# A change to a kernel

A Trainium2 kernel in raw Bass. Each change is traced through the code before it is run; then its result is given, and at the end why.

## The inputs

From the reference program:

~~~python
kernel_name = 'mk_cond_seq_d2_seqx_r8_6b625c'
~~~

The reference program's inputs, by name, type and shape:

~~~text
x: float32 [16, 128, 144]
cond_1152: float32 [16, 144]
L0_cond_Wq: float32 [144, 144]
L0_cond_Wk: float32 [144, 144]
L0_cond_Wv: float32 [144, 144]
L0_cond_Wp: float32 [144, 144]
L0_cond_bp: float32 [144]
L0_cond_W1: float32 [144, 576]
L0_cond_b1: float32 [576]
L0_cond_W2: float32 [576, 144]
L0_cond_b2: float32 [144]
L0_cond_Wa: float32 [144, 864]
L0_cond_ba: float32 [864]
L1_cond_W_qkv: float32 [144, 432]
L1_cond_b_qkv: float32 [432]
L1_cond_W_proj: float32 [144, 144]
L1_cond_b_proj: float32 [144]
L1_cond_W_fc1: float32 [144, 576]
L1_cond_b_fc1: float32 [576]
L1_cond_W_fc2: float32 [576, 144]
L1_cond_b_fc2: float32 [144]
L1_cond_W_ada: float32 [144, 864]
L1_cond_b_ada: float32 [864]
~~~

## The kernel

This version passes the check below. Parts that the changes do not touch are left out, as marked.

~~~python
from contextlib import ExitStack
import concourse.bass as bass
from concourse import mybir
F32 = mybir.dt.float32
F16 = mybir.dt.float16
BF16 = mybir.dt.bfloat16
ALU = mybir.AluOpType
ACT = mybir.ActivationFunctionType
AX_X = mybir.AxisListType.X
B, T, D = 16, 128, 144
H = 16
HD = D // H
FF = 4 * D
EPS = 1e-6
PAIRS = B // 4
TOK = 2 * T
NJ, NG = 4, 4
SLOT = 128 // NJ
# ... lines 19 to 24 stand in the diff
QK, VC = 2 * NG * 128, D
WCOLS = QK + VC + FF
WS = 16.0
HALF = D // 2
FCH = (FF + 127) // 128
# ... lines 30 to 37 stand in the diff
    return pair * per_pair + k
def wait(eng, sem, value):
    if not (isinstance(value, int) and value <= 0):
        eng.wait_ge(sem, value)
def two_layer_kernel(nc, x, c_rep, w_cat, w_proj, w_fc2, w_ada, wmask, qkmask, batch_sel, out):
    ctx = ExitStack()
    with ctx:
        def sb(name, shape, dt):
            return ctx.enter_context(nc.sbuf_tensor(name, shape, dt))
        def sem(name):
            return ctx.enter_context(nc.semaphore(name))
# ... lines 49 to 51 left out
        ident16 = sb("ident16", [128, 128], F16)
        identb = sb("identb", [128, 128], BF16)
        causal = sb("causal", [128, NG, 128], BF16)
# ... lines 55 to 57 left out
        qkmask_sb = sb("qkmask_sb", [128, 2], F32)
        c_sb = sb("c_sb", [HALF + 1, 2, MREP], F32)
        sc_sb = sb("sc_sb", [HALF + 1, 2, MREP], F32)
        w_raw = sb("w_raw", [KR, CH, WCOLS], F32)
        w_t = sb("w_t", [KR, WCOLS], F16)
        w16 = [sb(f"w16_{l}", [KR, CH, WCOLS], F16) for l in range(2)]
        wp_sb = [sb(f"wp_sb{l}", [HALF + 1, 2, D], F32) for l in range(2)]
        w2_sb = [sb(f"w2_sb{l}", [128, FCH, D], F32) for l in range(2)]
        wa_sb = [sb(f"wa_sb{l}", [HALF + 1, 2, MOD], F32) for l in range(2)]
# ... lines 67 to 69 left out
        x_in = [sb(f"x_in{l}", [128, 2, D], F32) for l in range(2)]
        x_mid = [sb(f"x_mid{l}", [128, 2, D], F32) for l in range(2)]
        x_next = [sb(f"x_next{l}", [128, 2, D], F32) for l in range(2)]
        x_fin = [sb(f"x_fin{l}", [128, 2, D], F32) for l in range(2)]
        gated = [sb(f"gated{l}", [128, 2, D], F32) for l in range(2)]
# ... lines 75 to 80 left out
        ln_t = [sb(f"ln_t{l}", [128, 2, D], F32) for l in range(2)]
        ln_h = [sb(f"ln_h{l}", [128, 2, D], F32) for l in range(2)]
        h_cat = [sb(f"h_cat{l}", [128, 2, CAT], F16) for l in range(2)]
        hT = [sb(f"hT{l}", [KR, CH, TOK], F16) for l in range(2)]
        v_aug = [sb(f"v_aug{l}", [128, 2, H, HD + 1], F32) for l in range(2)]
        qk_lo = [sb(f"qk_lo{l}", [128, 4, 2 * TOK], F16) for l in range(2)]
        qkT = [sb(f"qkT{l}", [128, 2 * NG, TOK], F16) for l in range(2)]
# ... lines 88 to 94 stand in the diff
        onT = [sb(f"onT{l}", [HALF + 1, 2, 2, 128], F32) for l in range(2)]
        ffT = [sb(f"ffT{l}", [128, FCH, TOK], F32) for l in range(2)]
        ps = [ctx.enter_context(nc.psum_tensor(f"ps{l}", [128, 4, 512], F32)) for l in range(2)]
        const_in, sel_in, c_in = sem("const_in"), sem("sel_in"), sem("c_in")
        wraw_in = per_layer(sem, "wraw_in")
        wa_in, wp_in = per_layer(sem, "wa_in"), per_layer(sem, "wp_in")
# ... lines 101 to 108 left out
        mod_ps = per_layer(sem, "mod_ps")
# ... lines 110 to 116 left out
        hi_done = per_layer(sem, "hi_done")
        hcat_ok = per_layer(sem, "hcat_ok")
        hT_ps = per_layer(sem, "hT_ps")
        hT_sb = per_layer(sem, "hT_sb")
        v_ps, v_sb = per_layer(sem, "v_ps"), per_layer(sem, "v_sb")
        qk_ps = per_layer(sem, "qk_ps")
        qk_hi = per_layer(sem, "qk_hi")
        qk_ok = per_layer(sem, "qk_ok")
        s_ps = per_layer(sem, "s_ps")
        mx_ok = per_layer(sem, "mx_ok")
        mneg_ok = per_layer(sem, "mneg_ok")
        mT_ps, mT_sb = per_layer(sem, "mT_ps"), per_layer(sem, "mT_sb")
        m_moved = [[sem(f"m_moved{l}{b}") for b in range(2)] for l in range(2)]
        st_ps = per_layer(sem, "st_ps")
        exp_ok = per_layer(sem, "exp_ok")
        cut_begun = per_layer(sem, "cut_begun")
        cut_ok = per_layer(sem, "cut_ok")
        av_ps = per_layer(sem, "av_ps")
        o_sb = per_layer(sem, "o_sb")
        on_ps = per_layer(sem, "on_ps")
        rden_ok = per_layer(sem, "rden_ok")
        on_ok = per_layer(sem, "on_ok")
        onT_ps, onT_sb = per_layer(sem, "onT_ps"), per_layer(sem, "onT_sb")
        pj_ps = per_layer(sem, "pj_ps")
        gated_ok = per_layer(sem, "gated_ok")
        xmid_ok = per_layer(sem, "xmid_ok")
        f_ps, f_sb = per_layer(sem, "f_ps"), per_layer(sem, "f_sb")
# ... lines 144 to 166 stand in the diff
            sp.dma_start(wmask_sb[:, :], wmask).then_inc(const_in, 16)
            sp.dma_start(qkmask_sb[:, :], qkmask).then_inc(const_in, 16)
            sp.dma_start(selc[:, :], batch_sel).then_inc(sel_in, 16)
            for st in range(2):
                sp.sem_inc(y_stored[st], 16)
            for l in range(2):
                sp.dma_start(wa_sb[l][:, :, :], w_ada[l]).then_inc(wa_in[l], 16)
                if l == 1:
                    sp.wait_ge(w_ok[0], CH)
# ... lines 176 to 188 stand in the diff
            turns(sp, step)
            for st in range(2):
                sp.wait_ge(y_stored[st], at(PAIRS, 16, 16))
        @block.gpsimd
        def _(pool):
            nc.gpsimd.memset(ident[:, :], 0.0).then_inc(zeroed, 1)
            nc.gpsimd.memset(causal[:, :, :], 0.0).then_inc(zeroed, 1)
            nc.gpsimd.memset(minus_half[:, :], -0.5).then_inc(zeroed, 1)
            nc.gpsimd.memset(eps_sb[:, :], EPS).then_inc(zeroed, 1)
            pool.wait_ge(zeroed, 4)
            nc.gpsimd.affine_select(out=ident[:, :], in_=ident[:, :], compare_op=ALU.not_equal, fill=1.0,
# ... lines 200 to 224 stand in the diff
        def _(act):
            act.wait_ge(c_in, 16)
            act.wait_ge(ones_ok, 1)
            nc.scalar.activation(sc_sb[0:HALF, :, :], c_sb[0:HALF, :, :], ACT.Silu).then_inc(silu_ok, 1)
            act.wait_ge(ident_ok, 2)
            nc.scalar.copy(ident16[:, :], ident[:, :]).then_inc(consts_ok, 1)
            nc.scalar.copy(identb[:, :], ident[:, :]).then_inc(consts_ok, 1)
            act.wait_ge(const_in, 32)
            for l in range(2):
                act.wait_ge(ada_ps[l], 1)
                nc.scalar.copy(mod_f[l][:, :].rearrange("p (a n) -> p a n", a=2),
                               ps[l][0:MREP, 0:2, 0:MOD // 2]).then_inc(ada_sb[l], 1)
                act.wait_ge(wraw_in[l], 16)
                for k in range(CH):
                    if CH * l + k > 0:
# ... lines 240 to 248 stand in the diff
                        wait(act, f_ps[st], at(turn, 3, 0))
                    else:
                        act.wait_ge(qk_ps[st], at(turn, 4, 4))
                        act.wait_ge(v_ps[st], at(turn, 1, 1))
# ... lines 253 to 309 stand in the diff
            nc.vector.memset(sc_sb[:, :, :], 1.0).then_inc(ones_ok, 1)
            for l in range(2):
                nc.vector.memset(h_cat[l][:, :, 3 * D:CAT], 1.0).then_inc(ones_ok, 1)
                nc.vector.memset(v_aug[l][:, :, :, HD], 1.0).then_inc(ones_ok, 1)
                nc.vector.memset(o_nat[l][:, :, :, HALF], 1.0).then_inc(ones_ok, 1)
                nc.vector.memset(ffT[l][64:128, FCH - 1, :], 1.0).then_inc(ones_ok, 1)
# ... lines 316 to 318 left out
            def modulation(l):
                f, r, p = mod_f[l], mod_r, mod_b[l]
                if l == 1:
                    dve.wait_ge(mod_ok[0], 1)
                dve.wait_ge(ada_sb[l], 1)
                scales = f[:, :].rearrange("p (a s n) -> p a s n", a=2, s=3)[:, :, 1, :]
                nc.vector.tensor_scalar(scales, scales, 1.0, None, ALU.add).then_inc(ada_one[l], 1)
                dve.wait_ge(ada_one[l], 1)
                nc.vector.tensor_copy(p[:, :], f[:, :]).then_inc(ada_split[l], 1)
                dve.wait_ge(ada_split[l], 1)
                for q in (32, 64):
                    nc.vector.tensor_tensor(r[q:q + 32, :], f[q:q + 32, :], p[q:q + 32, :],
                                            ALU.subtract).then_inc(ada_split[l], 1)
                dve.wait_ge(ada_split[l], 3)
                for q in (32, 64):
                    nc.vector.tensor_copy(p[q:q + 32, :], r[q:q + 32, :]).then_inc(ada_split[l], 1)
                dve.wait_ge(ada_split[l], 5)
                nc.vector.tensor_tensor(f[64:96, :], r[64:96, :], p[64:96, :],
                                        ALU.subtract).then_inc(ada_split[l], 1)
                dve.wait_ge(ada_split[l], 6)
                nc.vector.tensor_copy(p[64:96, :], f[64:96, :]).then_inc(mod_ok[l], 1)
            for l in range(2):
                modulation(l)
                for k in range(CH):
# ... lines 343 to 349 stand in the diff
                dve.sem_inc(aggr_begun[st], 1)
                for b in range(2):
                    nc.vector.bn_aggr(out=mv[st][:, b, :], in_=stats[st][:, b, :]).then_inc(mv_done[st], 1)
                dve.wait_ge(mv_done[st], at(turn, 4, 2 * n + 2))
                dve.wait_ge(mod_ps[st], at(turn, 2, n + 1))
                for b in range(2):
# ... lines 356 to 372 stand in the diff
                nc.vector.tensor_copy(gated[st][:, :, :],
                                      ps[st][:, 1, 0:2 * D].rearrange("p (b d) -> p b d", b=2)).then_inc(gated_ok[st], 1)
                dve.wait_ge(gated_ok[st], at(turn, 4, 2 * n + 1))
                nc.vector.tensor_tensor(gated[st][:, :, :], ps[st][:, 0, 0:2 * D].rearrange("p (b d) -> p b d", b=2),
# ... lines 377 to 411 stand in the diff
                    dve.wait_ge(rden_ok[st], at(turn, 2, b + 1))
                    wait(dve, onT_ps[st], at(turn, 2, 0))
                    for c in range(2):
                        hs = slice(c * H // 2, (c + 1) * H // 2)
                        nc.vector.tensor_tensor(
# ... lines 417 to 428 stand in the diff
                    else:
                        dve.wait_ge(y_stored[st], at(it, 16, 16))
                        residual(st, turn, 1, x_mid[st], x_fin[st], xout_ok[st])
            turns(dve, step)
        @block.tensor
        def _(pe):
            pe.wait_ge(silu_ok, 1)
            for l in range(2):
                pe.wait_ge(wa_in[l], 16)
                for n in range(2):
                    for c in range(2):
                        last = nc.tensor.matmul(ps[l][0:MREP, n, 0:MOD // 2], sc_sb[:, c, :],
                                                wa_sb[l][:, c, n * MOD // 2:(n + 1) * MOD // 2],
                                                start=(c == 0), stop=(c == 1))
                last.then_inc(ada_ps[l], 1)
# ... lines 444 to 446 left out
            def modulation(layer, st, it, at_b, cols):
                for b in range(2):
                    n = cols.stop - cols.start
                    last = nc.tensor.matmul(at_b(b), sel[:, bass.ds(first_row(st, it) + b, 1), :].rearrange("p a t -> p (a t)"),
                                            mod_b[layer][:, cols], start=True, stop=True)
                return last
            def transpose_h(st, bank):
                dst = ps[st][0:KR, bank, :].bitcast(F16).rearrange("p (c t) -> p c t", c=CH)
                for b in range(2):
                    for c in range(CH):
                        last = nc.tensor.transpose(dst[:, c, b * T:(b + 1) * T],
                                                   h_cat[st][:, b, c * KR:(c + 1) * KR], ident16[:, :])
                return last
            def stacked(out, layer, st, cols):
                for c in range(CH):
                    last = nc.tensor.matmul(out, w16[layer][:, c, cols], hT[st][:, c, :], start=(c == 0), stop=(c == CH - 1))
                return last
            def q_and_k(layer, st, gp):
                for n in range(2):
                    g = 2 * gp + n
# ... lines 467 to 506 stand in the diff
            def by_query(st, b):
                for g in range(NG):
                    last = nc.tensor.transpose(ps[st][:, 3 - b, g * 128:(g + 1) * 128], oT[st][:, g, :], ident[:, :])
                last.then_inc(on_ps[st], 1)
            def by_channel(st, b):
                for c in range(2):
# ... lines 513 to 532 stand in the diff
                        for c in range(CH):
# ... lines 534 to 620 stand in the diff
                    for b in range(2):
                        for m in range(FCH):
                            rows = 128 if m < FCH - 1 else FLAST + 1
                            last = nc.tensor.matmul(ps[st][:, 0, b * D:(b + 1) * D], ffT[st][0:rows, m, b * T:(b + 1) * T],
                                                    w2_sb[layer][0:rows, m, :], start=(m == 0), stop=(m == FCH - 1))
                    last.then_inc(y_ps[st], 1)
            turns(pe, step)
def _layout(inputs):
    import numpy as np
    f = {k: np.asarray(v) for k, v in inputs.items()}
    def slots(w, third):
        w = w.reshape(-1, NG, NJ, HD)
        o = np.zeros((w.shape[0], NG, NJ, SLOT), w.dtype)
        for p in range(3):
            o[..., p * HD:(p + 1) * HD] = w
        o[..., MROW] = third
        return o.reshape(w.shape[0], -1)
    def cat(wq, wk, wv, w1, bq, bk, bv, b1):
# ... lines 639 to 641 left out
        rows = np.concatenate([w, w, w, hi, lo, np.zeros((CAT - 3 * D - 2, WCOLS), w.dtype)], axis=0)
        return np.ascontiguousarray(rows.reshape(CH, KR, WCOLS).transpose(1, 0, 2))
    def halves(w, bias):
        o = np.zeros((HALF + 1, 2, w.shape[1]), w.dtype)
        o[:HALF] = w.reshape(2, HALF, -1).transpose(1, 0, 2)
        o[HALF, 0] = bias
        return o
    def hidden(w, bias):
        o = np.zeros((FCH * 128, w.shape[1]), w.dtype)
        o[:FF] = w
        o[FF] = bias
        return np.ascontiguousarray(o.reshape(FCH, 128, -1).transpose(1, 0, 2))
    z = np.zeros(D, np.float32)
# ... lines 655 to 661 left out
    a["w_fc2_0"] = hidden(f["L0_cond_W2"], f["L0_cond_b2"])
    a["w_fc2_1"] = hidden(f["L1_cond_W_fc2"], f["L1_cond_b_fc2"])
# ... lines 664 to 666 left out
    c_rep = np.zeros((HALF + 1, 2, MREP), c.dtype)
    for p in range(3):
        c_rep[:HALF, :, 32 * p:32 * p + B] = c.T.reshape(2, HALF, B).transpose(1, 0, 2)
    a["c_rep"] = c_rep
    r = np.arange(CAT).reshape(CH, KR).T
    low = ((r >= D) & (r < 2 * D)) | (r == 3 * D + 1)
    a["wmask"] = np.ascontiguousarray(np.where(low, WS, 0.0).astype(np.float32))
    slot = np.arange(128) % SLOT
    q_low = (slot >= 2 * HD) & (slot < 3 * HD)
    k_low = (slot >= HD) & (slot < 2 * HD)
    a["qkmask"] = np.stack([np.where(q_low, 1 / WS, 0.0), np.where(k_low, 1 / WS, 0.0)], axis=1).astype(np.float32)
    a["batch_sel"] = (np.arange(MREP)[:, None] % 32 == np.arange(B)[None]).astype(np.float32)
    return a
def kernel(**inputs):
# ... lines 681 to 687 left out
    out = nc.dram_tensor("out_dram", (B, T, D), F32, kind="ExternalOutput").ap()
# ... lines 689 to 693 left out
~~~

## The check

Each version is built for the chip and then run in the instruction-level simulator with its race detector on. The run must end, and the outputs must be finite and agree with the reference within bounds. A version can fail by a data race, a semaphore race, a deadlock, NaN or inf, wrong values, a read of memory that it has not written, or a refusal by the build. The simulator fills memory that was never written with NaN and refuses most reads of bytes that still belong to an earlier tile.

## Change 1, to the kernel above

~~~diff
--- before.py
+++ after.py
@@ -19,6 +19,8 @@
 PARTS = 3 * HD
 MROW = PARTS
 MS = 64.0
+UNITS = 2 * NJ
+NPROB = 4
 CH = 4
 KR = 109
 CAT = CH * KR
@@ -30,8 +32,18 @@
 FLAST = FF - 128 * (FCH - 1)
 MOD = 6 * D
 MREP = 96
-STEPS = 19
-LAG = 9
+WAY = ([("norm_stats", 0, 0.0), ("norm_rows", 0, 2.0), ("norm_parts", 0, 3.0), ("turn_h", 0, 4.2), ("v", 0, 6.0)]
+       + [("qk", i, 7.0 + i) for i in range(4)]
+       + [("score", i, 11.5 + 0.65 * i) for i in range(8)]
+       + [("maxima", 0, 15.0), ("maxima", 1, 17.7)]
+       + [("weight", i, 18.5 + 0.7 * i) for i in range(8)]
+       + [("value", i, 20.5 + 0.7 * i) for i in range(8)]
+       + [("by_query", 0, 24.5), ("by_channel", 0, 26.0), ("by_query", 1, 26.7), ("by_channel", 1, 28.2)]
+       + [("project", 0, 29.5), ("norm_stats", 1, 31.5), ("norm_rows", 1, 33.5), ("norm_parts", 1, 34.5)]
+       + [("turn_h", 1, 35.7)] + [("hidden", i, 37.5 + i) for i in range(3)]
+       + [("mlp_out", 0, 41.0)])
+SPAN = 45.0
+LAG = 22.5
 def first_row(stream, pair):
     return 2 * (PAIRS * stream + pair)
 def at(pair, per_pair, k):
@@ -88,7 +100,7 @@
         mx = [sb(f"mx{l}", [128, 2, NJ, NG], F32) for l in range(2)]
         mneg = [sb(f"mneg{l}", [128, 2, NG, NJ], F16) for l in range(2)]
         mrow = [[sb(f"mrow{l}{b}", [NJ, NG, 128], F16) for b in range(2)] for l in range(2)]
-        probs = [[sb(f"probs{l}{k}", [128, 2, NG, 128], F32) for k in range(2)] for l in range(2)]
+        probs = [sb(f"probs{l}", [128, NPROB, NG, 128], F32) for l in range(2)]
         oT = [sb(f"oT{l}", [128, NG, 128], F32) for l in range(2)]
         rden = [sb(f"rden{l}", [128, 2, H], F32) for l in range(2)]
         o_nat = [sb(f"o_nat{l}", [128, 2, 2, HALF + 1], F32) for l in range(2)]
@@ -144,23 +156,21 @@
         y_ps = per_layer(sem, "y_ps")
         xout_ok = per_layer(sem, "xout_ok")
         block = ctx.enter_context(nc.Block())
+        lead = [(t + l * SPAN, 0, l, name, k) for l in range(2) for name, k, t in WAY]
+        follow = [(t + LAG, 1, l, name, k) for t, _, l, name, k in lead]
+        within = sorted(lead + [e for e in follow if e[0] < 2 * SPAN])
+        over = sorted((t - 2 * SPAN, st, l, name, k) for t, st, l, name, k in follow if t >= 2 * SPAN)
         def turns(eng, step):
-            def go(s, st, it):
-                layer, k = s // STEPS, s % STEPS
-                step(k, layer, st, it, 2 * it + layer)
-            for s in range(2 * STEPS):
-                go(s, 0, 0)
-                if s >= LAG:
-                    go(s - LAG, 1, 0)
+            for _, st, l, name, k in within:
+                step(name, k, l, st, 0, l)
             with eng.Fori(1, PAIRS) as i:
-                for s in range(2 * STEPS):
-                    go(s, 0, i)
-                    if s < LAG:
-                        go(2 * STEPS - LAG + s, 1, i - 1)
+                for t, st, l, name, k in sorted(within + [(t, 2, l, name, k) for t, _, l, name, k in over]):
+                    if st == 2:
+                        step(name, k, l, 1, i - 1, 2 * (i - 1) + l)
                     else:
-                        go(s - LAG, 1, i)
-            for s in range(LAG):
-                go(2 * STEPS - LAG + s, 1, PAIRS - 1)
+                        step(name, k, l, st, i, 2 * i + l)
+            for _, st, l, name, k in over:
+                step(name, k, l, st, PAIRS - 1, 2 * (PAIRS - 1) + l)
         @block.sync
         def _(sp):
             sp.dma_start(c_sb[:, :, :], c_rep).then_inc(c_in, 16)
@@ -176,13 +186,13 @@
                 sp.dma_start(w_raw[:, :, :], w_cat[l]).then_inc(wraw_in[l], 16)
                 sp.dma_start(wp_sb[l][:, :, :], w_proj[l]).then_inc(wp_in[l], 16)
                 sp.dma_start(w2_sb[l][:, :, :], w_fc2[l]).then_inc(wp_in[l], 16)
-            def step(s, layer, st, it, turn):
-                if s in (7, 8):
-                    b = s - 7
+            def step(stage, k, layer, st, it, turn):
+                if stage == "maxima":
+                    b = k
                     sp.wait_ge(mT_sb[st], at(turn, 2, b + 1))
                     sp.dma_start(qkT[st][MROW:128:SLOT, 0:NG, b * T:(b + 1) * T],
                                  mrow[st][b][:, :, :]).then_inc(m_moved[st][b], 16)
-                if s == 18 and layer == 1:
+                if stage == "mlp_out" and layer == 1:
                     sp.wait_ge(xout_ok[st], at(turn, 1, 1))
                     sp.dma_start(out[bass.ds(first_row(st, it), 2), :, :].rearrange("b t d -> t b d"),
                                  x_fin[st][:, :, :]).then_inc(y_stored[st], 16)
@@ -200,25 +210,24 @@
                                     base=0, pattern=[[-1, 128]], channel_multiplier=1).then_inc(ident_ok, 1)
             nc.gpsimd.affine_select(out=causal[:, :, :], in_=causal[:, :, :], compare_op=ALU.is_ge, fill=-1e30,
                                     base=0, pattern=[[0, NG], [-1, 128]], channel_multiplier=1).then_inc(ident_ok, 1)
-            def step(s, layer, st, it, turn):
-                if s == 0 and layer == 0:
+            def step(stage, k, layer, st, it, turn):
+                if stage == "norm_stats" and k == 0 and layer == 0:
                     wait(pool, xmid_ok[st], at(turn, 1, -1))
                     pool.dma_start(x_in[st][:, :, :],
                                    x[bass.ds(first_row(st, it), 2), :, :].rearrange("b t d -> t b d")
                                    ).then_inc(x_loaded[st], 16)
-                if s in (0, 15):
-                    n = 0 if s == 0 else 1
+                if stage == "norm_stats":
+                    n = k
                     pool.wait_ge(mv_done[st], at(turn, 4, 2 * n + 2))
                     nc.gpsimd.tensor_tensor(veps[st][:, :], mv[st][:, :, 1], eps_sb[:, :], ALU.add).then_inc(veps_done[st], 1)
                     pool.wait_ge(veps_done[st], at(turn, 2, n + 1))
                     nc.gpsimd.tensor_tensor(rstd[st][:, :], veps[st][:, :], minus_half[:, :], ALU.pow).then_inc(rstd_done[st], 1)
-                if 8 <= s < 12 and layer == 0:
-                    u = s - 8
-                    pool.wait_ge(exp_ok[st], at(turn, 4, u + 1))
+                if stage == "weight" and layer == 0:
+                    pool.wait_ge(exp_ok[st], at(turn, UNITS, k + 1))
                     pool.sem_inc(cut_begun[st], 1)
-                    p = probs[st][u % 2][:, :, :, :].rearrange("k j g q -> k (j g) q")
+                    p = probs[st][:, k % NPROB, :, :]
                     nc.gpsimd.affine_select(out=p, in_=p, compare_op=ALU.is_ge, fill=0.0, base=0,
-                                            pattern=[[0, 2 * NG], [1, 128]],
+                                            pattern=[[0, NG], [1, 128]],
                                             channel_multiplier=-1).then_inc(cut_ok[st], 1)
             turns(pool, step)
         @block.scalar
@@ -240,9 +249,9 @@
                         act.wait_ge(w_ok[(CH * l + k - 1) // CH], (CH * l + k - 1) % CH + 1)
                     nc.scalar.activation(w_t[:, :], w_raw[:, k, :], ACT.Copy,
                                          scale=wmask_sb[:, k:k + 1]).then_inc(w_lo[l], 1)
-            def step(s, layer, st, it, turn):
-                if s in (1, 16):
-                    n = 0 if s == 1 else 1
+            def step(stage, k, layer, st, it, turn):
+                if stage == "turn_h":
+                    n = k
                     bank = 2 if n == 0 else 0
                     act.wait_ge(hT_ps[st], at(turn, 2, n + 1))
                     if n == 0:
@@ -253,57 +262,54 @@
                     nc.scalar.copy(hT[st][:, :, :],
                                    ps[st][0:KR, bank, :].bitcast(F16).rearrange("p (c t) -> p c t", c=CH)
                                    ).then_inc(hT_sb[st], 1)
-                if s == 2:
+                if stage == "v":
                     act.wait_ge(v_ps[st], at(turn, 1, 1))
-                    wait(act, av_ps[st], at(turn, 4, 0))
+                    wait(act, av_ps[st], at(turn, UNITS, 0))
                     nc.scalar.activation(v_aug[st][:, :, :, 0:HD],
                                          ps[st][:, 3, 0:2 * D].rearrange("p (b h d) -> p b h d", b=2, h=H),
                                          ACT.Copy, scale=1.0 / WS).then_inc(v_sb[st], 1)
-                if s in (2, 3):
-                    for gp in (0, 1) if s == 2 else (2, 3):
-                        act.wait_ge(qk_ps[st], at(turn, 4, gp + 1))
-                        wait(act, qk_ok[st], at(turn, 4, 0))
-                        nc.scalar.activation(qk_lo[st][:, gp, :], ps[st][:, gp, :], ACT.Copy,
-                                             scale=qkmask_sb[:, gp // 2:gp // 2 + 1]).then_inc(qk_hi[st], 1)
-                if s in (7, 8):
-                    b = s - 7
+                if stage == "qk":
+                    act.wait_ge(qk_ps[st], at(turn, 4, k + 1))
+                    wait(act, qk_ok[st], at(turn, 4, 0))
+                    nc.scalar.activation(qk_lo[st][:, k, :], ps[st][:, k, :], ACT.Copy,
+                                         scale=qkmask_sb[:, k // 2:k // 2 + 1]).then_inc(qk_hi[st], 1)
+                if stage == "maxima":
+                    b = k
                     act.wait_ge(mT_ps[st], at(turn, 2, b + 1))
                     wait(act, m_moved[st][b], at(turn, 16, 0))
                     nc.scalar.copy(mrow[st][b][:, :, :],
-                                   ps[st][0:NJ, 2 + b, 0:256].bitcast(F16).rearrange("p (g q) -> p g q", g=NG)
+                                   ps[st][0:NJ, 3 - b, 0:256].bitcast(F16).rearrange("p (g q) -> p g q", g=NG)
                                    ).then_inc(mT_sb[st], 1)
-                if 8 <= s < 12:
-                    u = s - 8
-                    act.wait_ge(st_ps[st], at(turn, 4, u + 1))
-                    wait(act, av_ps[st], at(turn, 4, max(u - 1, 0)))
-                    nc.scalar.activation(probs[st][u % 2][:, :, :, :],
-                                         ps[st][:, 0:2, :].rearrange("p j (g q) -> p j g q", g=NG),
+                if stage == "weight":
+                    act.wait_ge(st_ps[st], at(turn, UNITS, k + 1))
+                    wait(act, av_ps[st], at(turn, UNITS, k + 1 - NPROB))
+                    nc.scalar.activation(probs[st][:, k % NPROB, :, :],
+                                         ps[st][:, k % 2, :].rearrange("p (g q) -> p g q", g=NG),
                                          ACT.Exp, scale=float(HD) ** -0.5).then_inc(exp_ok[st], 1)
-                if s in (10, 12):
-                    b = 0 if s == 10 else 1
-                    act.wait_ge(av_ps[st], at(turn, 4, 2 * b + 2))
+                if stage == "by_query":
+                    b = k
+                    act.wait_ge(av_ps[st], at(turn, UNITS, NJ * (b + 1)))
                     wait(act, on_ps[st], at(turn, 2, b))
                     nc.scalar.copy(oT[st][:, :, :],
                                    ps[st][:, 2, :].rearrange("p (g q) -> p g q", g=NG)).then_inc(o_sb[st], 1)
-                if s in (12, 14):
-                    b = 0 if s == 12 else 1
+                if stage == "by_channel":
+                    b = k
                     act.wait_ge(onT_ps[st], at(turn, 2, b + 1))
                     wait(act, pj_ps[st], at(turn, 1, 0))
                     nc.scalar.copy(onT[st][:, b, :, :],
                                    ps[st][0:HALF + 1, 3 - b, 0:256].rearrange("p (c q) -> p c q", c=2)
                                    ).then_inc(onT_sb[st], 1)
-                if s == 17:
+                if stage == "hidden":
                     func = ACT.Silu if layer == 0 else ACT.Gelu_apprx_tanh
+                    act.wait_ge(f_ps[st], at(turn, 3, k + 1))
                     wait(act, y_ps[st], at(turn, 1, 0))
-                    for k in range(3):
-                        act.wait_ge(f_ps[st], at(turn, 3, k + 1))
-                        if k < 2:
-                            o = ffT[st][:, 2 * k:2 * k + 2, :]
-                            i = ps[st][:, 1 + k, :].rearrange("p (c t) -> p c t", c=2)
-                        else:
-                            o = ffT[st][0:FLAST, FCH - 1, :]
-                            i = ps[st][0:FLAST, 3, 0:TOK]
-                        nc.scalar.activation(o, i, func, scale=1.0 / WS).then_inc(f_sb[st], 1)
+                    if k < 2:
+                        o = ffT[st][:, 2 * k:2 * k + 2, :]
+                        i = ps[st][:, 1 + k, :].rearrange("p (c t) -> p c t", c=2)
+                    else:
+                        o = ffT[st][0:FLAST, FCH - 1, :]
+                        i = ps[st][0:FLAST, 3, 0:TOK]
+                    nc.scalar.activation(o, i, func, scale=1.0 / WS).then_inc(f_sb[st], 1)
             turns(act, step)
         @block.vector
         def _(dve):
@@ -343,7 +349,7 @@
                     dve.wait_ge(w_lo[l], k + 1)
                     nc.vector.scalar_tensor_tensor(out=w16[l][:, k, :], in0=w_raw[:, k, :], scalar=WS,
                                                    in1=w_t[:, :], op0=ALU.mult, op1=ALU.subtract).then_inc(w_ok[l], 1)
-            def layer_norm(st, turn, n, x_sb, mod_at):
+            def norm_stats(st, turn, n, x_sb, mod_at):
                 for b in range(2):
                     nc.vector.bn_stats(out=stats[st][:, b, :], in_=x_sb[:, b, :]).then_inc(st_done[st], 1)
                 dve.wait_ge(st_done[st], at(turn, 4, 2 * n + 2))
@@ -356,17 +362,19 @@
                     nc.vector.scalar_tensor_tensor(out=ln_t[st][:, b, :], in0=x_sb[:, b, :], scalar=mv[st][:, b, 0:1],
                                                    in1=mod_at(b)[:, D:2 * D], op0=ALU.subtract,
                                                    op1=ALU.mult).then_inc(t_done[st], 1)
+            def norm_rows(st, turn, n, mod_at):
                 dve.wait_ge(rstd_done[st], at(turn, 2, n + 1))
                 for b in range(2):
                     dve.wait_ge(t_done[st], at(turn, 4, 2 * n + b + 1))
                     nc.vector.scalar_tensor_tensor(out=ln_h[st][:, b, :], in0=ln_t[st][:, b, :],
                                                    scalar=rstd[st][:, b:b + 1], in1=mod_at(b)[:, 0:D],
                                                    op0=ALU.mult, op1=ALU.add).then_inc(h_done[st], 1)
+            def norm_parts(st, turn, n):
                 dve.wait_ge(h_done[st], at(turn, 4, 2 * n + 2))
                 wait(dve, hT_ps[st], at(turn, 2, n))
-                for k in range(2):
-                    nc.vector.tensor_copy(h_cat[st][:, :, k * D:(k + 1) * D], ln_h[st][:, :, :]).then_inc(hi_done[st], 1)
-                dve.wait_ge(hi_done[st], at(turn, 4, 2 * n + 2))
+                for p in range(2):
+                    nc.vector.tensor_copy(h_cat[st][:, :, p * D:(p + 1) * D], ln_h[st][:, :, :]).then_inc(hi_done[st], 1)
+                dve.wait_ge(hi_done[st], at(turn, 4, 2 * n + 1))
                 nc.vector.tensor_tensor(h_cat[st][:, :, 2 * D:3 * D], ln_h[st][:, :, :], h_cat[st][:, :, 0:D],
                                         ALU.subtract).then_inc(hcat_ok[st], 1)
             def residual(st, turn, n, x_sb, x_out, done):
@@ -377,35 +385,40 @@
                                         gated[st][:, :, :], ALU.mult).then_inc(gated_ok[st], 1)
                 dve.wait_ge(gated_ok[st], at(turn, 4, 2 * n + 2))
                 nc.vector.tensor_tensor(x_out[:, :, :], x_sb[:, :, :], gated[st][:, :, :], ALU.add).then_inc(done, 1)
-            def step(s, layer, st, it, turn):
-                if s == 0:
-                    if layer == 0:
+            def step(stage, k, layer, st, it, turn):
+                x_sb = ((x_in, x_next)[layer], x_mid)[k % 2][st]
+                first = 2 * k
+                if stage == "norm_stats":
+                    if k == 1:
+                        dve.wait_ge(xmid_ok[st], at(turn, 1, 1))
+                    elif layer == 0:
                         dve.wait_ge(x_loaded[st], at(it, 16, 16))
                     else:
                         dve.wait_ge(xout_ok[st], at(turn, 1, 0))
-                    layer_norm(st, turn, 0, (x_in, x_next)[layer][st], lambda b: ps[st][:, b, :])
-                if s in (2, 3):
-                    for gp in (0, 1) if s == 2 else (2, 3):
-                        dve.wait_ge(qk_hi[st], at(turn, 4, gp + 1))
-                        wait(dve, st_ps[st], at(turn, 4, 0))
-                        nc.vector.scalar_tensor_tensor(
-                            out=qkT[st][:, 2 * gp:2 * gp + 2, :].rearrange("p g t -> p (g t)"),
-                            in0=ps[st][:, gp, :], scalar=1.0 / WS, in1=qk_lo[st][:, gp, :],
-                            op0=ALU.mult, op1=ALU.subtract).then_inc(qk_ok[st], 1)
-                if 4 <= s < 8:
-                    u = s - 4
-                    b, half = u // 2, u % 2
-                    dve.wait_ge(s_ps[st], at(turn, 4, u + 1))
-                    nc.vector.tensor_reduce(mx[st][:, b, 2 * half:2 * half + 2, :],
-                                            ps[st][:, 0:2, :].rearrange("p j (g k) -> p j g k", g=NG),
+                    norm_stats(st, turn, k, x_sb, lambda b: ps[st][:, first + b, :])
+                if stage == "norm_rows":
+                    norm_rows(st, turn, k, lambda b: ps[st][:, first + b, :])
+                if stage == "norm_parts":
+                    norm_parts(st, turn, k)
+                if stage == "qk":
+                    dve.wait_ge(qk_hi[st], at(turn, 4, k + 1))
+                    wait(dve, st_ps[st], at(turn, UNITS, 0))
+                    nc.vector.scalar_tensor_tensor(
+                        out=qkT[st][:, 2 * k:2 * k + 2, :].rearrange("p g t -> p (g t)"),
+                        in0=ps[st][:, k, :], scalar=1.0 / WS, in1=qk_lo[st][:, k, :],
+                        op0=ALU.mult, op1=ALU.subtract).then_inc(qk_ok[st], 1)
+                if stage == "score":
+                    b, j = k // NJ, k % NJ
+                    dve.wait_ge(s_ps[st], at(turn, UNITS, k + 1))
+                    nc.vector.tensor_reduce(mx[st][:, b, j, :], ps[st][:, k % 4, :].rearrange("p (g k) -> p g k", g=NG),
                                             AX_X, ALU.max).then_inc(mx_ok[st], 1)
-                    if half == 1:
-                        dve.wait_ge(mx_ok[st], at(turn, 4, u + 1))
+                    if j == NJ - 1:
+                        dve.wait_ge(mx_ok[st], at(turn, UNITS, k + 1))
                         wait(dve, mT_ps[st], at(turn, 2, 0))
                         nc.vector.tensor_scalar(mneg[st][:, b, :, :], mx[st][:, b, :, :].rearrange("p j g -> p g j"),
                                                 -1.0 / MS, None, ALU.mult).then_inc(mneg_ok[st], 1)
-                if s in (11, 13):
-                    b = 0 if s == 11 else 1
+                if stage == "by_query":
+                    b = k
                     dve.wait_ge(on_ps[st], at(turn, 2, b + 1))
                     heads = ps[st][:, 3 - b, :].rearrange("p (h s) -> p h s", h=H)
                     nc.vector.reciprocal(out=rden[st][:, b, :], in_=heads[:, :, HD]).then_inc(rden_ok[st], 1)
@@ -417,12 +430,10 @@
                             o_nat[st][:, b, c, 0:HALF].rearrange("p (h d) -> p h d", d=HD), heads[:, hs, 0:HD],
                             rden[st][:, b, hs].unsqueeze(2).broadcast_to([128, H // 2, HD]),
                             ALU.mult).then_inc(on_ok[st], 1)
-                if s == 15:
+                if stage == "project":
                     dve.wait_ge(pj_ps[st], at(turn, 1, 1))
                     residual(st, turn, 0, (x_in, x_next)[layer][st], x_mid[st], xmid_ok[st])
-                    dve.wait_ge(xmid_ok[st], at(turn, 1, 1))
-                    layer_norm(st, turn, 1, x_mid[st], lambda b: ps[st][:, 2 + b, :])
-                if s == 18:
+                if stage == "mlp_out":
                     dve.wait_ge(y_ps[st], at(turn, 1, 1))
                     if layer == 0:
                         residual(st, turn, 1, x_mid[st], x_next[st], xout_ok[st])
@@ -467,40 +478,33 @@
                     last = stacked(ps[st][:, gp, n * TOK:(n + 1) * TOK], layer, st, slice(g * 128, (g + 1) * 128))
                 last.then_inc(qk_ps[st], 1)
             def scores(layer, st, u):
-                b, half = u // 2, u % 2
+                b, r = u // NJ, SLOT * (u % NJ)
                 ts = slice(b * T, (b + 1) * T)
                 if layer == 0:
-                    for jj in range(2):
-                        nc.tensor.matmul(ps[st][:, jj, :], identb[:, :], causal[:, :, :], start=True, stop=False,
-                                         skip_group_check=True)
+                    nc.tensor.matmul(ps[st][:, u % 4, :], identb[:, :], causal[:, :, :], start=True, stop=False,
+                                     skip_group_check=True)
                 for g in range(NG):
-                    for jj in range(2):
-                        r = SLOT * (2 * half + jj)
-                        last = nc.tensor.matmul(ps[st][:, jj, g * 128:(g + 1) * 128], qkT[st][r:r + PARTS, g, ts],
-                                                qkT[st][r:r + PARTS, NG + g, ts], start=(layer == 1), stop=True,
-                                                skip_group_check=True)
+                    last = nc.tensor.matmul(ps[st][:, u % 4, g * 128:(g + 1) * 128], qkT[st][r:r + PARTS, g, ts],
+                                            qkT[st][r:r + PARTS, NG + g, ts], start=(layer == 1), stop=True,
+                                            skip_group_check=True)
                 last.then_inc(s_ps[st], 1)
             def scores_by_key(st, u):
-                b, half = u // 2, u % 2
+                b, r = u // NJ, SLOT * (u % NJ)
                 ts = slice(b * T, (b + 1) * T)
                 for g in range(NG):
-                    for jj in range(2):
-                        r = SLOT * (2 * half + jj)
-                        last = nc.tensor.matmul(ps[st][:, jj, g * 128:(g + 1) * 128], qkT[st][r:r + PARTS + 1, NG + g, ts],
-                                                qkT[st][r:r + PARTS + 1, g, ts], start=True, stop=True,
-                                                skip_group_check=True)
+                    last = nc.tensor.matmul(ps[st][:, u % 2, g * 128:(g + 1) * 128],
+                                            qkT[st][r:r + PARTS + 1, NG + g, ts], qkT[st][r:r + PARTS + 1, g, ts],
+                                            start=True, stop=True, skip_group_check=True)
                 last.then_inc(st_ps[st], 1)
             def values(st, u):
-                b, half = u // 2, u % 2
+                b, j = u // NJ, u % NJ
                 for g in range(NG):
-                    for jj in range(2):
-                        j = 2 * half + jj
-                        last = nc.tensor.matmul(ps[st][SLOT * j:SLOT * j + HD + 1, 2, g * 128:(g + 1) * 128],
-                                                v_aug[st][:, b, NJ * g + j, :], probs[st][u % 2][:, jj, g, :],
-                                                start=True, stop=True, skip_group_check=True)
+                    last = nc.tensor.matmul(ps[st][SLOT * j:SLOT * j + HD + 1, 2, g * 128:(g + 1) * 128],
+                                            v_aug[st][:, b, NJ * g + j, :], probs[st][:, u % NPROB, g, :],
+                                            start=True, stop=True, skip_group_check=True)
                 last.then_inc(av_ps[st], 1)
             def maxima(st, b):
-                dst = ps[st][0:NJ, 2 + b, 0:256].bitcast(F16).rearrange("p (g q) -> p g q", g=NG)
+                dst = ps[st][0:NJ, 3 - b, 0:256].bitcast(F16).rearrange("p (g q) -> p g q", g=NG)
                 for g in range(NG):
                     last = nc.tensor.transpose(dst[:, g, :], mneg[st][:, b, g, :], ident16[:, :])
                 last.then_inc(mT_ps[st], 1)
@@ -513,20 +517,15 @@
                     last = nc.tensor.transpose(ps[st][0:HALF + 1, 3 - b, c * 128:(c + 1) * 128],
                                                o_nat[st][:, b, c, :], ident[:, :])
                 last.then_inc(onT_ps[st], 1)
-            def values_ready(layer, st, it, turn, u):
-                if layer == 0:
-                    pe.wait_ge(cut_ok[st], at(it, 4, u + 1))
-                else:
-                    pe.wait_ge(exp_ok[st], at(turn, 4, u + 1))
-            def step(s, layer, st, it, turn):
-                if s == 0:
+            def step(stage, k, layer, st, it, turn):
+                if stage == "norm_stats" and k == 0:
                     pe.wait_ge(mod_ok[layer], 1)
                     wait(pe, xout_ok[st], at(turn, 1, 0))
                     modulation(layer, st, it, lambda b: ps[st][:, b, 0:2 * D], slice(0, 2 * D)).then_inc(mod_ps[st], 1)
-                if s == 1:
-                    pe.wait_ge(hcat_ok[st], at(turn, 2, 1))
-                    transpose_h(st, 2).then_inc(hT_ps[st], 1)
-                if s == 2:
+                if stage == "turn_h":
+                    pe.wait_ge(hcat_ok[st], at(turn, 2, k + 1))
+                    transpose_h(st, 2 if k == 0 else 0).then_inc(hT_ps[st], 1)
+                if stage == "v":
                     pe.wait_ge(hT_sb[st], at(turn, 2, 1))
                     pe.wait_ge(w_ok[layer], CH)
                     for b in range(2):
@@ -534,87 +533,67 @@
                             last = nc.tensor.matmul(ps[st][:, 3, b * D:(b + 1) * D], hT[st][:, c, b * T:(b + 1) * T],
                                                     w16[layer][:, c, QK:QK + D], start=(c == 0), stop=(c == CH - 1))
                     last.then_inc(v_ps[st], 1)
-                    q_and_k(layer, st, 0)
-                    q_and_k(layer, st, 1)
-                if s == 3:
-                    q_and_k(layer, st, 2)
-                    pe.wait_ge(v_sb[st], at(turn, 1, 1))
-                    q_and_k(layer, st, 3)
-                if s == 4:
-                    pe.wait_ge(qk_ok[st], at(turn, 4, 4))
-                    scores(layer, st, 0)
-                if s == 5:
-                    pe.wait_ge(mx_ok[st], at(turn, 4, 1))
-                    scores(layer, st, 1)
-                if s == 6:
-                    pe.wait_ge(mx_ok[st], at(turn, 4, 2))
-                    scores(layer, st, 2)
-                    pe.wait_ge(mneg_ok[st], at(turn, 2, 1))
-                    maxima(st, 0)
-                if s == 7:
-                    pe.wait_ge(mx_ok[st], at(turn, 4, 3))
-                    scores(layer, st, 3)
-                if s == 8:
-                    pe.wait_ge(mneg_ok[st], at(turn, 2, 2))
-                    maxima(st, 1)
-                    pe.wait_ge(m_moved[st][0], at(turn, 16, 16))
-                    scores_by_key(st, 0)
-                if s == 9:
-                    pe.wait_ge(exp_ok[st], at(turn, 4, 1))
-                    scores_by_key(st, 1)
-                    values_ready(layer, st, it, turn, 0)
-                    pe.wait_ge(mT_sb[st], at(turn, 2, 1))
-                    values(st, 0)
-                if s == 10:
-                    pe.wait_ge(exp_ok[st], at(turn, 4, 2))
-                    pe.wait_ge(m_moved[st][1], at(turn, 16, 16))
-                    scores_by_key(st, 2)
-                    values_ready(layer, st, it, turn, 1)
-                    values(st, 1)
-                if s == 11:
-                    pe.wait_ge(exp_ok[st], at(turn, 4, 3))
-                    scores_by_key(st, 3)
-                    pe.wait_ge(o_sb[st], at(turn, 2, 1))
-                    pe.wait_ge(mT_sb[st], at(turn, 2, 2))
-                    by_query(st, 0)
-                    values_ready(layer, st, it, turn, 2)
-                    values(st, 2)
-                if s == 12:
-                    pe.wait_ge(on_ok[st], at(turn, 4, 2))
-                    by_channel(st, 0)
-                    values_ready(layer, st, it, turn, 3)
-                    values(st, 3)
-                if s == 13:
-                    pe.wait_ge(o_sb[st], at(turn, 2, 2))
-                    by_query(st, 1)
-                    pe.wait_ge(exp_ok[st], at(turn, 4, 4))
+                if stage == "qk":
+                    if k == 3:
+                        pe.wait_ge(v_sb[st], at(turn, 1, 1))
+                    q_and_k(layer, st, k)
+                if stage == "score":
+                    if k == 0:
+                        pe.wait_ge(qk_ok[st], at(turn, 4, 4))
+                    if k >= 4:
+                        pe.wait_ge(mx_ok[st], at(turn, UNITS, k - 3))
+                    if k == 7:
+                        pe.wait_ge(mT_sb[st], at(turn, 2, 1))
+                    scores(layer, st, k)
+                if stage == "maxima":
+                    pe.wait_ge(mneg_ok[st], at(turn, 2, k + 1))
+                    maxima(st, k)
+                if stage == "weight":
+                    if k == 0:
+                        pe.wait_ge(mx_ok[st], at(turn, UNITS, 6))
+                    if k >= 2:
+                        pe.wait_ge(exp_ok[st], at(turn, UNITS, k - 1))
+                    pe.wait_ge(m_moved[st][k // NJ], at(turn, 16, 16))
+                    scores_by_key(st, k)
+                if stage == "value":
+                    if layer == 0:
+                        pe.wait_ge(cut_ok[st], at(it, UNITS, k + 1))
+                    else:
+                        pe.wait_ge(exp_ok[st], at(turn, UNITS, k + 1))
+                    if k == 0:
+                        pe.wait_ge(mT_sb[st], at(turn, 2, 2))
+                    if k == NJ:
+                        pe.wait_ge(o_sb[st], at(turn, 2, 1))
+                    values(st, k)
+                if stage == "by_query":
+                    pe.wait_ge(o_sb[st], at(turn, 2, k + 1))
+                    by_query(st, k)
+                if stage == "by_channel":
+                    pe.wait_ge(on_ok[st], at(turn, 4, 2 * k + 2))
+                    by_channel(st, k)
+                if stage == "project":
+                    pe.wait_ge(exp_ok[st], at(turn, UNITS, UNITS))
                     modulation(layer, st, it, lambda b: ps[st][:, 1, b * D:(b + 1) * D], slice(2 * D, 3 * D))
-                if s == 14:
-                    pe.wait_ge(on_ok[st], at(turn, 4, 4))
-                    by_channel(st, 1)
-                if s == 15:
                     pe.wait_ge(onT_sb[st], at(turn, 2, 2))
                     pe.wait_ge(wp_in[layer], 32)
                     for b in range(2):
                         for c in range(2):
-                            k = HALF + 1 - c
-                            last = nc.tensor.matmul(ps[st][:, 0, b * D:(b + 1) * D], onT[st][0:k, b, c, :],
-                                                    wp_sb[layer][0:k, c, :], start=(c == 0), stop=(c == 1))
+                            rows = HALF + 1 - c
+                            last = nc.tensor.matmul(ps[st][:, 0, b * D:(b + 1) * D], onT[st][0:rows, b, c, :],
+                                                    wp_sb[layer][0:rows, c, :], start=(c == 0), stop=(c == 1))
                     last.then_inc(pj_ps[st], 1)
-                    modulation(layer, st, it, lambda b: ps[st][:, 2 + b, 0:2 * D], slice(3 * D, 5 * D)).then_inc(mod_ps[st], 1)
-                if s == 16:
-                    pe.wait_ge(hcat_ok[st], at(turn, 2, 2))
-                    transpose_h(st, 0).then_inc(hT_ps[st], 1)
-                if s == 17:
-                    pe.wait_ge(hT_sb[st], at(turn, 2, 2))
-                    for m in range(FCH):
+                    modulation(layer, st, it, lambda b: ps[st][:, 2 + b, 0:2 * D],
+                               slice(3 * D, 5 * D)).then_inc(mod_ps[st], 1)
+                if stage == "hidden":
+                    if k == 0:
+                        pe.wait_ge(hT_sb[st], at(turn, 2, 2))
+                    for m in range(2 * k, min(2 * k + 2, FCH)):
                         rows = 128 if m < FCH - 1 else FLAST
                         w0 = QK + D + 128 * m
-                        last = stacked(ps[st][0:rows, 1 + m // 2, (m % 2) * TOK:(m % 2 + 1) * TOK], layer, st,
+                        last = stacked(ps[st][0:rows, 1 + k, (m % 2) * TOK:(m % 2 + 1) * TOK], layer, st,
                                        slice(w0, w0 + rows))
-                        if m % 2 == 1 or m == FCH - 1:
-                            last.then_inc(f_ps[st], 1)
-                if s == 18:
+                    last.then_inc(f_ps[st], 1)
+                if stage == "mlp_out":
                     pe.wait_ge(f_sb[st], at(turn, 3, 1))
                     modulation(layer, st, it, lambda b: ps[st][:, 1, b * D:(b + 1) * D], slice(5 * D, 6 * D))
                     pe.wait_ge(f_sb[st], at(turn, 3, 3))
~~~

### Trace

1. Hunks in diff order.
 - Constants: `UNITS = 8`, `NPROB = 4`, and a timed list `WAY` with `SPAN = 45.0`, `LAG = 22.5` in place of 19 numbered steps.
 - `probs`: two tensors per stream become one with 4 slots.
 - `turns`: one sorted event list (`within`, `over`) that every engine walks.
 - SP: `maxima` moves `mrow` into `qkT`; `mlp_out` stores.
 - Pool: loads `x_in`, computes `veps`/`rstd`, cuts one probs slot per `weight`.
 - ACT: `hT`, `v_aug`, `qk_lo`, `mrow` (bank 3 - b), exp (bank k % 2), `oT`, `onT`, `ffT`.
 - DVE: the norm is split in three; the `hi_done` wait becomes 2n+1; maxima are per unit in bank k % 4; the residual is separate.
 - PE: scores in bank u % 4, scores_by_key in bank u % 2, values in bank 2, maxima in bank 3 - b; all waits are rewritten.

2. Space for `probs`. Before: 2 tensors × 2·4·128·4 = 8192 bytes per partition per stream. After: 4·4·128·4 = 8192. No growth.

3. Event order in one stream, from `WAY`. Scores are at 11.5 + 0.65i: 11.5, 12.15, 12.8, 13.45, 14.1, 14.75, 15.4, 16.05. Maxima are at 15.0 and 17.7. Weights are at 18.5 + 0.7i: 18.5, 19.2, 19.9, 20.6, 21.3, 22.0, 22.7, 23.4. Values are at 20.5 + 0.7i: 20.5, 21.2, 21.9, 22.6, 23.3, 24.0, 24.7, 25.4. `by_query` 0 is at 24.5, `by_channel` 0 at 26.0, `by_query` 1 at 26.7. Stream 1 is the same list plus 22.5.

4. Does the wrap into `Fori` keep each stream in order? Stream 1, layer 1 has offset 67.5, so way times from 22.5 up go to `over`: value 3 becomes 0.1 and `mlp_out` becomes 18.5. Stream 1's next layer 0 starts at 22.5, after 18.5. The turn used is `2 * (i - 1) + l`. The order holds, and the final loop over `over` finishes the last pair.

5. Norm. `hi_done` gains 2 per norm. At turn 0, n = 0 the wait is for 1, which is the copy p = 0 into columns 0:D. The subtract reads exactly `h_cat[st][:, :, 0:D]`, so its operand is covered. The copy p = 1 writes D:2D, and PE reads that after `hcat_ok`, raised by the later subtract. Is copy 1 finished by then? The Trainium skill (VectorE page) calls the queue strict FIFO and describes a DRAIN before the next op starts, but warns that it is no visibility fence for a same-engine read. Here the reader is PE, through a later instruction's completion. This stays a small possibility of a race rather than a shown one.

6. Banks in the front part. `qk` 2 writes bank 2 after `hT_sb` 1; `qk` 3 writes bank 3 after `v_sb` 1. Score 0 waits `qk_ok` 4. Score 4 reuses bank 0 after `mx_ok` 1, score 7 bank 3 after `mx_ok` 4. `maxima(st, 0)` writes bank 3 after `mneg_ok` 1, which follows `mx_ok` 4. Score 7 then waits `mT_sb` 1, so ACT has left bank 3. ACT's maxima 0 (15.0) comes before score 7 (16.05) and needs nothing later from PE. Closed.

7. Maxima 1 writes bank 2 after `mneg_ok` 2, which follows `mx_ok` 8, so score 6 has been read. Weight 0 and 1 take banks 0 and 1 with scores 4 and 5 read. Weight k ≥ 2 waits `exp_ok` k-1, the exp of unit k-2 in the same bank. Closed.

8. Probs slots. Exp k waits `av_ps` at k + 1 - 4: exp 4 needs 1, exp 7 needs 4. PE's value 0 (20.5) precedes weight 4 (21.3), and value 3 (22.6) precedes weight 7 (23.4). The slots alone cause no cycle.

9. Bank 2 between the two batches. PE at value 4: `if k == NJ: pe.wait_ge(o_sb[st], at(turn, 2, 1))`. At turn 0 this asks for `o_sb[0] >= 1`. Who raises it? Only ACT's `by_query` branch: `nc.scalar.copy(oT[st]...).then_inc(o_sb[st], 1)`, for k = 0 at 24.5. Can ACT reach 24.5 while PE stands at 23.3?

10. Stream 0, layer 0, in sorted order on PE: weight 5 (22.0), value 3 (22.6), weight 6 (22.7), value 4 (23.3), weight 7 (23.4). On ACT: weight 6 (22.7), weight 7 (23.4), then `by_query` 0 (24.5). ACT's weight 7 begins with `act.wait_ge(st_ps[st], at(turn, UNITS, k + 1))`, that is `st_ps[0] >= 8`.

11. `st_ps` gains one per `scores_by_key`. When PE reaches value 4 it has issued weights 0 to 6, so `st_ps[0]` stops at 7. The eighth comes from weight 7, which stands after value 4 on PE. PE waits for `o_sb` 1; ACT, before its `oT` copy, waits for `st_ps` 8; PE cannot supply that while it waits. The cycle is closed.

12. Could another event break it? Stream 1's events from 22.5 up interleave but touch only index 1 of these semaphores. `o_sb[0]` is still 0, since this is the first turn, and the printed code has no other increment of it. The gap 23.3 against 23.4 is far above float rounding, and all engines use the same list. `av_ps` already reaches 4 after value 3, so ACT's own condition for the copy would hold, but its program position is too late.

13. Remaining places. `by_query` 1 writes bank 2 after `o_sb` 2. `project` writes bank 1 after `exp_ok` 8 and banks 2 and 3 after `onT_sb` 2. `hidden` k uses bank 1 + k after `hT_sb` 2, which follows the norm's reads. `mlp_out` waits for `f_sb`. No further fault appears.

14. Weighing. The cycle of steps 9 to 11 is met on every schedule, in the first layer of the first pair. The relaxed `hi_done` wait lies earlier in time but is only a possible race, and FIFO order on the Vector queue speaks against it. The forecast is that PE stops at value 4 and ACT at weight 7, and the run never ends.

Verdict before the run: it deadlocks (chance of passing: 4 in 100).

### Result

The version deadlocked.

~~~text
DeadlockException: Deadlock detected!
simulate(): machine quiescent with 24 timeline(s) still parked — deadlock:
  Core 0: PE waits for ACT, ACT waits for PE.
  The program has branches, so an instruction said to be still to come may never run.
  Core 0: PE is stuck at I-2307 (Matmult, kernel.py:502): o_sb0 (Sem191) is 0 and must be >= 1. ACT I-479 (TensorCopy, kernel.py:293) would add 1, but comes 2 instructions after I-476, where ACT is stuck; 7 more instructions would add to it.
  Core 0: ACT is stuck at I-476 (EventSemaphore, just before kernel.py:286): st_ps0 (Sem181) is 7 and must be >= 8. PE I-2316 (Matmult, kernel.py:495) would add 1, but comes 8 instructions after I-2307, where PE is stuck; 24 more instructions would add to it.
  Core 0: DVE i
~~~

## Trying a fix

Steps 9 to 11 found this cycle: PE at I-2307 wants `o_sb0` 1, ACT at I-476 wants `st_ps0` 8. The fault is the time 24.5 of `by_query` 0; 23.2 puts it after value 3 and before value 4. The DVE entry is cut off.

~~~diff
--- before.py
+++ after.py
@@ -39,5 +39,5 @@
        + [("weight", i, 18.5 + 0.7 * i) for i in range(8)]
        + [("value", i, 20.5 + 0.7 * i) for i in range(8)]
-       + [("by_query", 0, 24.5), ("by_channel", 0, 26.0), ("by_query", 1, 26.7), ("by_channel", 1, 28.2)]
+       + [("by_query", 0, 23.2), ("by_channel", 0, 26.0), ("by_query", 1, 26.7), ("by_channel", 1, 28.2)]
        + [("project", 0, 29.5), ("norm_stats", 1, 31.5), ("norm_rows", 1, 33.5), ("norm_parts", 1, 34.5)]
        + [("turn_h", 1, 35.7)] + [("hidden", i, 37.5 + i) for i in range(3)]
~~~

ACT copies `oT` after exp 6, when `av_ps` can reach 4; PE then runs `by_query` 0 and value 4, and weight 7 follows. Every producer now stands earlier in the list, in both streams and layers. Bank 3 is already free, since weight 0 follows `mT_sb` 1 and score 7 is read before maxima 1. No space is added. The `hi_done` wait and hidden races remain the risk. Chance of passing: 77 in 100.

The patched version passed the check.

The run confirms that the new time lets the run end with right outputs; the patched version was not run on a chip. It cures the cycle: PE still waits for the `oT` copy before issuing `weight` 7, but ACT now makes that copy before it waits for `weight` 7. By the printed order (not run), moving `value` 4 to just behind `weight` 7 would also break the cycle. "Every producer now stands earlier" is false: `weight` raises and awaits `st_ps` within one event.

## Why change 1 failed

The rule comes from the code and the message: each engine meets its waits in program order. In the earlier kernel PE issued `scores_by_key(st, 3)` before its wait on `o_sb`, and ACT's first `oT` copy stood at step 10, before the last exp at step 11. A chip would be harmed too (not run): the Trainium skill's page on debugging hangs lists unsatisfiable semaphore waits as a cause.

The trace in hindsight. The forecast was right, and steps 9 to 11 decided it. Two side remarks are false. Step 1 says that on PE "all waits are rewritten", but the diff keeps some, such as `pe.wait_ge(mod_ok[layer], 1)` and the wait on `xout_ok`. Step 5 credits the skill's VectorE page with the strict FIFO queue, which the skill states on its TensorE and PSUM pages; the DRAIN and its warning are on the VectorE page. Step 12's claim that no other event breaks the cycle is confirmed by the deadlock. Step 5's doubt about the shortened `hi_done` wait stays open for the chip: that wait also stands in the patched version, and the simulator's pass shows only that its checks did not object. That doubt did not bear on the result.

To carry over. When a change re-times stages that several engines walk in one shared order, list each engine's order around every buffer reuse. Check that the stage which frees the buffer comes, on its engine, before any stage that waits, directly or through a third engine, for work queued behind the reuse on the other engine.
